# A change to a kernel

A Trainium2 kernel in raw Bass. Each change is traced through the code before it is run; then its result is given, and at the end why.

## The inputs

From the reference program:

~~~python
kernel_name = 'mk_seq_preln_d1_jaxref_r4_16c52b'
_drawn_inputs = setup_inputs
def setup_inputs(seed: int=0):
    np.random.seed(seed)
    _w = jnp.asarray
    def _L0_attn_setup():
        import jax, jax.numpy as jnp
        import numpy as np
        B, N, D = (2, 512, 256)
        H, DH = (16, 64)
        SOFTCLAMP = 50.0
        SCALE = DH ** (-0.5)
        key = jax.random.key(seed)
        ks = jax.random.split(key, 5)
        std = D ** (-0.5)
        return {'x': jax.random.normal(ks[0], (B, N, D), dtype=jnp.float32), 'Wq': jax.random.normal(ks[1], (H * DH, D), dtype=jnp.float32) * std, 'Wk': jax.random.normal(ks[2], (H * DH, D), dtype=jnp.float32) * std, 'Wv': jax.random.normal(ks[3], (H * DH, D), dtype=jnp.float32) * std, 'Wo': jax.random.normal(ks[4], (D, H * DH), dtype=jnp.float32) * std}
    _L0_attn_in = _L0_attn_setup()
    def _L0_ffn_setup():
        import jax, jax.numpy as jnp
        import numpy as np
        D, FF, E, K = (256, 256, 8, 2)
        B, S = (4, 256)
        def _gelu(x):
            return jax.nn.gelu(x, approximate=False)
        key = jax.random.key(seed)
        ks = jax.random.split(key, 12)
        s = 0.02
        return {'x': jax.random.normal(ks[0], (B, S, D), jnp.float32), 'gate_w': jax.random.normal(ks[1], (D, E), jnp.float32) * s, 'gate_b': jnp.zeros((E,), jnp.float32), 'sw1': jax.random.normal(ks[2], (D, FF), jnp.float32) * s, 'sb1': jnp.zeros((FF,), jnp.float32), 'sw2': jax.random.normal(ks[3], (FF, D), jnp.float32) * s, 'sb2': jnp.zeros((D,), jnp.float32), 'w1': jax.random.normal(ks[4], (E, D, FF), jnp.float32) * s, 'b1': jnp.zeros((E, FF), jnp.float32), 'w2': jax.random.normal(ks[5], (E, FF, D), jnp.float32) * s, 'b2': jnp.zeros((E, D), jnp.float32)}
    _L0_ffn_in = _L0_ffn_setup()
    _d = {'L0_attn_x': _L0_attn_in['x'], 'L0_attn_Wq': _L0_attn_in['Wq'], 'L0_attn_Wk': _L0_attn_in['Wk'], 'L0_attn_Wv': _L0_attn_in['Wv'], 'L0_attn_Wo': _L0_attn_in['Wo'], 'L0_ffn_gate_w': _L0_ffn_in['gate_w'], 'L0_ffn_gate_b': _L0_ffn_in['gate_b'], 'L0_ffn_sw1': _L0_ffn_in['sw1'], 'L0_ffn_sb1': _L0_ffn_in['sb1'], 'L0_ffn_sw2': _L0_ffn_in['sw2'], 'L0_ffn_sb2': _L0_ffn_in['sb2'], 'L0_ffn_w1': _L0_ffn_in['w1'], 'L0_ffn_b1': _L0_ffn_in['b1'], 'L0_ffn_w2': _L0_ffn_in['w2'], 'L0_ffn_b2': _L0_ffn_in['b2']}
    _x0 = _d['L0_attn_x']
    _d['L0_attn_x'] = jax.random.normal(jax.random.fold_in(jax.random.key(seed), 1), (16, 512, 256), dtype=_x0.dtype)
    del _x0
    return _d
def setup_inputs(seed=0):
    import zlib
    import numpy as np
    out = dict(_drawn_inputs(seed))
    spreads = {'L0_ffn_gate_b': (0.0, 0.521),
     'L0_ffn_sb1': (0.0, 0.536),
     'L0_ffn_sb2': (0.0, 0.1),
     'L0_ffn_b1': (0.0, 0.8),
     'L0_ffn_b2': (0.0, 0.332)}
    factors = {'L0_ffn_w1': 4.301, 'L0_ffn_w2': 4.011}
    for name, (base, spread) in spreads.items():
        noise = np.random.default_rng([zlib.crc32(name.encode()), seed]).standard_normal(out[name].shape)
        drawn = base * np.exp(spread * noise) if base else spread * noise
        out[name] = jnp.asarray(drawn.astype(out[name].dtype))
    for name, factor in factors.items():
        out[name] = (out[name] * factor).astype(out[name].dtype)
    return out
~~~

## The kernel

This version passes the check below. Parts that the changes do not touch are left out, as marked.

~~~python
from contextlib import ExitStack
import concourse.bass as bass
from concourse import mybir
F32 = mybir.dt.float32
F32R = mybir.dt.float32r
I32 = mybir.dt.int32
ALU = mybir.AluOpType
ACT = mybir.ActivationFunctionType
AX = mybir.AxisListType
P = 128
D = 256
DC = D // P
NSEQ, N = 16, 512
NT = N // P
TOKENS = NSEQ * N
H, DH = 16, 64
PAIRS = H // 2
QUAD = 4
QD = P // QUAD
PROBS = 4
HD = H * DH
FF = 256
FC = FF // P
E = 8
K = 2
SOFTCLAMP = 50.0
SCALE = DH ** -0.5
EPS = 1e-5
RSQRT_GUESS = float(0x5F3759DF)
NEWTON = 3
LN_STEPS = 4 + 3 * NEWTON
SCORE_UNITS = [[(0, 0)], [(1, 0), (3, N - P)], [(2, 0)]]
UNIT_COLS = [N, N, N // 2]
REGION = TOKENS + P
IDLE_ROW = E * REGION
ROWS = IDLE_ROW + P
GOES_TO, WEIGHT = (D + 3, 0), (D + 2, 1)
TOKEN, BASE = 2, D + 4
FIRST, SECOND = slice(TOKEN, BASE + D), slice(0, TOKEN + D)
ROW = BASE + D
FIRST_ROW, SECOND_ROW = D + 2 + D, TOKEN + D
NOWHERE = 1 << 20
TILES = TOKENS // P + E - 1
FULL = TOKENS // P - E + 1
XIN, YOUT, BATCH = 12, 4, 8
def ring_plan():
    def scores(i, p):
        return [("scores", i, p, u) for u in UNIT_ORDER]
    units = [("turn1", 0, 0, 0), ("qk", 0, 0, 0)]
    for i in range(NSEQ):
        for p in range(PAIRS):
            units += scores(i, p)
            if p + 1 < PAIRS:
                units += [("qk", i, p + 1, 0)]
            elif i + 1 < NSEQ:
                units += [("qk", i + 1, 0, 0)]
            if (i, p) == COUNT_FIRST:
                units += [("pos", i - 1, 0, 0)]
            if i >= 1 and p in FFN_UNITS:
                units += [(kind, i - 1, 0, 0) for kind in FFN_UNITS[p]]
            if i + 1 < NSEQ and p == 6:
                units += [("turn1", i + 1, 0, 0)]
            if p in V_UNITS:
                units += [("v", i, t, 0) for t in V_UNITS[p]]
            if i >= 1 and p in LATE_UNITS and (i, p) != COUNT_FIRST:
                units += [(LATE_UNITS[p], i - 1, 0, 0)]
    units += [(kind, NSEQ - 1, 0, 0) for kind in LAST_UNITS]
    return units
UNIT_ORDER = (2, 0, 1)
V_UNITS = {1: (0, 1, 2), 2: (3,)}
FFN_UNITS = {4: ("turn2",), 5: ("gate", "hidden"), 7: ("out",)}
LATE_UNITS = {5: "logits", 7: "pos"}
COUNT_FIRST = (NSEQ - 1, PAIRS - 1)
LAST_UNITS = ["turn2", "gate", "logits", "hidden", "pos", "out"]
RING = ring_plan()
AT = {unit: n for n, unit in enumerate(RING)}
EMPTIED_BY_ACT = ("scores", "v", "hidden")
EMPTIED = []
for unit in RING:
    by_act, by_dve = EMPTIED[-1] if EMPTIED else (0, 0)
    EMPTIED.append((by_act + 1, by_dve) if unit[0] in EMPTIED_BY_ACT else (by_act, by_dve + 1))
def block_program(nc, x, wqT, wkT, wvT, woT, gate_w, gate_b_rows, w1s, w1, w2s, w2,
                  b1s_cols, b2_rows, bias_cols, out):
    first = nc.dram_tensor("first", (ROWS, FIRST_ROW), F32).ap()
    second = nc.dram_tensor("second", (ROWS, SECOND_ROW), F32).ap()
    base = nc.dram_tensor("base", (ROWS, D), F32).ap()
    with ExitStack() as ctx:
        def sb(name, shape, dt=F32, stack=ctx):
            return stack.enter_context(nc.sbuf_tensor(name, shape, dt))
        def ps(name, shape):
            return ctx.enter_context(nc.psum_tensor(name, shape, F32))
        def sem(name):
            return ctx.enter_context(nc.semaphore(name))
        GATE = DC * E
        sizes = {"w_k": DC * HD, "w_q": DC * HD, "w_v": DC * HD, "w_o": PAIRS * D,
                 "w_1": GATE + DC * FF, "w_2": FC * D}
        with ExitStack() as arena:
            w_e1 = [sb(f"w_e1{s}", [P, DC, E * FF], F32R, arena) for s in ("h", "l")]
            w_e2 = [sb(f"w_e2{s}", [P, FC, E * D], F32R, arena) for s in ("h", "l")]
        with ExitStack() as arena:
            sb("under_e1_raw", [P, DC, E * FF], F32, arena)
            raw_e1 = sb("raw_e1", [P, DC, E * FF], F32, arena)
            sb("under_e2_raw", [P, FC, E * D], F32, arena)
            raw_e2 = sb("raw_e2", [P, FC, E * D], F32, arena)
        with ExitStack() as arena:
            raw = {}
            for name, n in sizes.items():
                sb(f"under_{name}_raw", [P, n], F32, arena)
                raw[name] = sb(f"{name}_raw", [P, n], F32, arena)
        split = {name: [sb(f"{name}{s}", [P, n], F32R) for s in ("h", "l")] for name, n in sizes.items()}
        w_k, w_q, w_v = ([w[:, :].rearrange("p (c f) -> p c f", c=DC) for w in split[name]]
                         for name in ("w_k", "w_q", "w_v"))
# ... lines 113 to 117 left out
        b1s = sb("b1s", [P, FC])
        gate_b = sb("gate_b", [E, 1])
        ident = sb("ident", [P, P])
        ones = sb("ones", [P, P])
        ones_r = sb("ones_r", [P, P], F32R)
        bias_of = sb("bias_of", [P, P], F32R)
        earlier = sb("earlier", [P, P], F32R)
        lower = sb("lower", [P, E, E])
        token_ids = sb("token_ids", [P, NT], I32)
        tile_no = sb("tile_no", [P, 1])
        region = sb("region", [P, K, E])
        weights_at = sb("weights_at", [P, K, E])
        with ExitStack() as under:
            gelu = sb("gelu", [P, FC, N], F32, under)
        x2T = [sb(f"x2T{s}", [P, DC, N], F32R) for s in ("h", "l")]
        hT = [x2T[1], x2T[0]]
        row = sb("row", [P, NT, ROW])
        gateT = sb("gateT", [E, N])
        table_call = sb("table_call", [P, 1])
        b_rows = sb("b_rows", [P, E * D], F32R)
        BIAS = E * D // P
        bias_raw = sb("bias_raw", [P, BIAS + D // P])
        bias_part = [sb(f"bias_{s}", [P, BIAS + D // P], F32R) for s in ("h", "l")]
        ln = {}
        for k in (1, 2):
            ln[k] = {"stats": sb(f"stats{k}", [P, NT, 6]), "mean_var": sb(f"mean_var{k}", [P, NT, 2])}
            for name in ("var_eps", "minus_half", "rstd", "newton"):
                ln[k][name] = sb(f"{name}{k}", [P, NT, 1])
        logit = sb("logit", [P, NT, E])
        norm1 = sb("norm1", [P, NT, 1])
        prob8 = sb("prob8", [P, NT, E])
        greater = sb("greater", [P, NT, E, E])
        equal = sb("equal", [P, NT, E, E])
        rank = sb("rank", [P, NT, E])
        chosen = sb("chosen", [P, K, NT, E], F32R)
        place = sb("place", [P, K, NT, E])
        taken = sb("taken", [P, K, NT + 1, E])
        totals_of = sb("totals_of", [P, K, NT, E])
        slots = sb("slots", [P, K, NT, 1])
        slot_ids = sb("slot_ids", [P, K, NT], I32)
        waiting = sb("waiting", [P, K, E])
        tiles_of = sb("tiles_of", [P, K, 2, E])
        starts = sb("starts", [P, K, 2, E])
        ends = sb("ends", [P, K, 2, E])
        before = equal[:, 0:2 * K, :, :]
        mine = sb("mine", [P, K, 2, E])
        found = sb("found", [P, 3, K, 2, E])
        looked_up = sb("looked_up", [P, 3, K, 1])
        table_cols = sb("table_cols", [P, 2, K])
        table = sb("table", [2 * K, P], I32)
        pad_at = sb("pad_at", [P, K, E], I32)
        with ExitStack() as arena:
            x_next = sb("x_next", [P, NT, D], F32, arena)
            x_res = sb("x_res", [P, NT, D], F32, arena)
            xnT = [sb(f"xnT{s}", [P, DC, N], F32R, arena) for s in ("h", "l")]
            v = sb("v", [P, NT, HD], F32, arena)
            kT = sb("kT", [P, 2, N], F32R, arena)
            oT = [sb(f"oT{s}", [P, N], F32R, arena) for s in ("h", "l")]
            weighed = sb("weighed", [P, N], F32, arena)
            probs = [[sb(f"prob{k}{u}", [P, 2, UNIT_COLS[u]], F32, arena) for u in range(3)]
                     for k in reversed(range(PROBS))][::-1]
            key_sum = [sb(f"key_sum{k}", [P, 2, N - P], F32, arena) for k in range(2)]
            norm = sb("norm", [P, N], F32, arena)
            qT = sb("qT", [P, 2, N], F32R, arena)
            q_lo = sb("q_lo", [P, 2, N], F32R, arena)
        with ExitStack() as arena:
            xin = [sb(f"xin{k}", [P, ROW], F32, arena) for k in range(XIN)]
            xinT = [[sb(f"xinT{k}{s}", [P, DC, P], F32R, arena) for s in ("h", "l")] for k in range(2)]
            act_out = [sb(f"act_out{k}", [P, FF], F32, arena) for k in range(2)]
            actT = [[sb(f"actT{k}{s}", [P, FC, P], F32R, arena) for s in ("h", "l")] for k in range(2)]
            y_out = [sb(f"y_out{k}", [P, D], F32, arena) for k in range(YOUT)]
            pad = sb("pad", [P, ROW], F32, arena)
            b2_of = sb("b2_of", [P, E * D], F32, arena)
        head_rows = [slice(0, DH), slice(DH, P)]
        earlier_f = norm[:, 0:P]
        ring = [ps(f"ring{k}", [P, 2, N]) for k in range(2)]
        acc = ps("acc", [P, 2, N])
        bank_o = ps("bank_o", [P, N])
        bank_d = ps("bank_d", [P, N])
        acc_tiles = acc[:, :, :].rearrange("p b (t d) -> p b t d", d=D)
        small_loaded = sem("small_loaded")
        hi_split = sem("hi_split")
        lo_split = sem("lo_split")
        v_split = sem("v_split")
        const_ready = sem("const_ready")
        const2_ready = sem("const2_ready")
        xnext_loaded = sem("xnext_loaded")
        xres_loaded = sem("xres_loaded")
        experts_loaded = [sem(f"experts_loaded{k}") for k in range(2)]
        ring_full = sem("ring_full")
        act_emptied = sem("act_emptied")
        dve_emptied = sem("dve_emptied")
        k_projected = sem("k_projected")
        qk_hi = sem("qk_hi")
        k_lo = sem("k_lo")
        exp_done = sem("exp_done")
        masked = sem("masked")
        sum_steps = sem("sum_steps")
        valued = sem("valued")
        den_done = sem("den_done")
        inverted = sem("inverted")
        zeroed = sem("zeroed")
        o_steps = sem("o_steps")
        projected = sem("projected")
        xn_hi = sem("xn_hi")
        x2_hi = sem("x2_hi")
        xn_ready = sem("xn_ready")
        x2n_ready = sem("x2n_ready")
        ln_steps = {1: sem("ln1_steps"), 2: sem("ln2_steps")}
        residual_added = sem("residual_added")
        gate_exp = sem("gate_exp")
        gate_steps = sem("gate_steps")
        chosen_ready = sem("chosen_ready")
        h_steps = sem("h_steps")
        slot_steps = sem("slot_steps")
        first_sent = sem("first_sent")
        second_sent = sem("second_sent")
        e_hi = sem("e_hi")
        e_lo = sem("e_lo")
        bias_split = sem("bias_split")
        bias_placed = sem("bias_placed")
        pad_ready = sem("pad_ready")
        pad_known = sem("pad_known")
        idle_padded = sem("idle_padded")
        later_padded = sem("later_padded")
        table_turned = sem("table_turned")
        cols_ready = sem("cols_ready")
        ones_copied = sem("ones_copied")
        lo_first = sem("lo_first")
        table_steps = sem("table_steps")
        table_ready = sem("table_ready")
        padded = sem("padded")
        b2_loaded = sem("b2_loaded")
        b2_added = sem("b2_added")
        xin_loaded = [sem(f"xin_loaded{k}") for k in range(XIN)]
        base_loaded = [sem(f"base_loaded{k}") for k in range(XIN)]
        turned = sem("turned")
        in_hi = sem("in_hi")
        in_lo = sem("in_lo")
# ... lines 257 to 262 left out
        y_ready = sem("y_ready")
        sent = [sem(f"sent{k}") for k in range(YOUT)]
        def rows(a):
            return a.rearrange("(c p) f -> p c f", p=P)
        def cols(name, a, b, src):
            return raw[name][:, a:b].rearrange("p (a b) -> p a b", b=src.shape[2]), src
# ... lines 269 to 273 left out
            cols("w_1", 0, GATE, rows(gate_w)),
            cols("w_1", GATE, GATE + DC * FF, rows(w1s)),
            cols("w_2", 0, FC * D, rows(w2s)),
        ]
        loaded = [sem(f"loaded{k}") for k in range(len(loads))]
        parts = [("w_k", 0), ("w_q", 1), ("w_o", 3), ("w_1", 5), ("w_2", 6)]
        x_tiles = x.rearrange("s (t p) d -> s p t d", p=P)
        out_rows = out.rearrange("s n d -> (s n) d")
        def tile_list():
            return [(k, j) for k in range(K) for j in range(TILES)]
        TILE = tile_list()
        LATER_SPLIT = {2: 2, 3: 3, 4: 4}
        SLOT_STEPS = NT + 5
        block = ctx.enter_context(nc.Block())
        @block.sync
        def _(sp):
            sp.dma_start(x_next[:, :, :], x_tiles[0]).then_inc(xnext_loaded, 16)
            for k, (dst, src) in enumerate(loads):
                sp.dma_start(dst, src).then_inc(loaded[k], 16)
                if k == 3:
                    sp.dma_start(bias_raw[:, :], bias_cols).then_inc(small_loaded, 16)
                    sp.dma_start(b1s[:, :], b1s_cols).then_inc(small_loaded, 16)
                    sp.dma_start(gate_b[:, :], gate_b_rows).then_inc(small_loaded, 16)
            sp.wait_ge(pad_ready, 2)
            sp.dma_start(first[IDLE_ROW:ROWS, :], pad[:, FIRST]).then_inc(idle_padded, 16)
            sp.dma_start(second[IDLE_ROW:ROWS, :], pad[:, SECOND]).then_inc(idle_padded, 16)
            sp.dma_start(base[IDLE_ROW:ROWS, :], pad[:, BASE:]).then_inc(idle_padded, 16)
            sp.wait_ge(bias_split, 2)
            sp.wait_ge(const2_ready, 1)
            for m, part in enumerate(bias_part):
                sp.dma_start(b_rows[m:m + 1, :].bitcast(F32), part[:, 0:BIAS].bitcast(F32)).then_inc(bias_placed, 16)
                sp.dma_start(sb2_rows[m:m + 1, :].bitcast(F32), part[:, BIAS:].bitcast(F32)).then_inc(bias_placed, 16)
            for i in range(NSEQ):
                if i + 1 < NSEQ:
                    sp.wait_ge(ring_full, AT["turn1", i, 0, 0] + 1)
                    sp.dma_start(x_next[:, :, :], x_tiles[i + 1]).then_inc(xnext_loaded, 16)
                if i >= 1:
                    sp.wait_ge(residual_added, i)
                sp.dma_start(x_res[:, :, :], x_tiles[i]).then_inc(xres_loaded, 16)
            def load_experts(k, dst, src):
                for c in range(DC):
                    sp.dma_start(dst[:, c, :].rearrange("p (e f) -> p e f", e=E),
                                 src.rearrange("e (c p) f -> c p e f", p=P)[c]).then_inc(experts_loaded[k], 16)
            def rows_from(where, cells):
                return nc.values_load_multi_w_load_instructions(
                    where, engines=(mybir.EngineType.SP,), min_val=0, max_val=IDLE_ROW,
                    skip_runtime_bounds_check_because="counts of at most 8192 tokens in a region, or the idle block")[1]
            sp.wait_ge(ring_full, AT["qk", NSEQ - 1, PAIRS - 1, 0] + 1)
            load_experts(0, raw_e1, w1)
            sp.wait_ge(projected, NSEQ * PAIRS)
            load_experts(1, raw_e2, w2)
            sp.dma_start(b2_of[:, :], b2_rows).then_inc(b2_loaded, 16)
            sp.wait_ge(pad_known, 1)
            sp.wait_ge(pad_ready, 4)
            pad_rows = rows_from(pad_at[0:1, :, :].rearrange("p k e -> p (k e)"), K * E)
            sp.wait_ge(first_sent, NSEQ * NT * 16)
            sp.wait_ge(idle_padded, 16 * 3)
            sp.wait_ge(table_ready, 1)
            def load_base(n):
                sp.dma_start(xin[n % XIN][:, BASE:],
                             base[bass.ds(tile_rows[n], P), :]).then_inc(base_loaded[n % XIN], 16)
            LAG = 2
            tile_rows = {}
            for n, (k, j) in enumerate(TILE):
                if j % BATCH == 0:
                    loaded_rows = rows_from(table[k:k + 1, j:j + BATCH], BATCH)
                    tile_rows.update({n + m: row for m, row in enumerate(loaded_rows) if j + m < TILES})
                if n == XIN:
                    for e in range(E):
                        sp.dma_start(first[bass.ds(pad_rows[e], P), :], pad[:, FIRST]).then_inc(padded, 16)
                if n == FULL:
                    sp.wait_ge(padded, 16 * E)
                    for e in range(E):
                        row = pad_rows[E + e]
                        sp.dma_start(second[bass.ds(row, P), :], pad[:, SECOND]).then_inc(later_padded, 16)
                        sp.dma_start(base[bass.ds(row, P), :], pad[:, BASE:]).then_inc(later_padded, 16)
                if n == TILES:
                    sp.wait_ge(second_sent, NSEQ * NT * 16)
                    sp.wait_ge(later_padded, 16 * 2 * E)
                if n >= XIN:
                    sp.wait_ge(sent[(n - XIN) % YOUT], 16 * ((n - XIN) // YOUT + 1))
                at = xin[n % XIN]
                if k == 0:
                    sp.dma_start(at[:, FIRST], first[bass.ds(tile_rows[n], P), :]).then_inc(xin_loaded[n % XIN], 16)
                else:
                    sp.dma_start(at[:, SECOND],
                                 second[bass.ds(tile_rows[n], P), :]).then_inc(xin_loaded[n % XIN], 16)
                if n == TILES + LAG:
                    for m in range(YOUT):
                        sp.wait_ge(sent[m], 16 * len([t for t in range(TILES) if t % YOUT == m]))
                if n >= TILES + LAG:
                    load_base(n - LAG)
            for n in range(len(TILE) - LAG, len(TILE)):
                load_base(n)
            for m in range(YOUT):
                sp.wait_ge(sent[m], 16 * len([t for t in range(len(TILE)) if t % YOUT == m]))
        @block.gpsimd
        def _(pool):
            nc.gpsimd.memset(ident[:, :], 0.0)
            nc.gpsimd.memset(ones[:, :], 1.0)
            nc.gpsimd.memset(earlier_f, 1.0)
            def clear_pad():
                nc.gpsimd.memset(pad[:, :], 0.0).then_inc(pad_ready, 1)
            def finish_pad():
                nc.gpsimd.iota(pad[:, GOES_TO[0]:GOES_TO[0] + 1].bitcast(I32), [[0, 1]], base=NOWHERE,
                               channel_multiplier=0)
                nc.gpsimd.iota(pad[:, GOES_TO[1]:GOES_TO[1] + 1].bitcast(I32), [[0, 1]], base=NOWHERE,
                               channel_multiplier=0).then_inc(pad_ready, 1)
            clear_pad()
            nc.gpsimd.memset(lower[:, :, :], 1.0)
            nc.gpsimd.memset(q_lo[:, :, :].bitcast(F32), 0.0)
            nc.gpsimd.memset(sb2_rows[:, :].bitcast(F32), 0.0).then_inc(const_ready, 1)
            pool.wait_ge(const_ready, 1)
            nc.gpsimd.affine_select(out=ident[:, :], in_=ident[:, :], compare_op=ALU.not_equal, fill=1.0,
                                    base=0, pattern=[[-1, P]], channel_multiplier=1).then_inc(const_ready, 1)
            nc.gpsimd.affine_select(out=lower[:, :, :], in_=lower[:, :, :], compare_op=ALU.is_gt, fill=0.0,
                                    base=0, pattern=[[1, E], [-1, E]], channel_multiplier=0)
            nc.gpsimd.affine_select(out=earlier_f, in_=earlier_f, compare_op=ALU.is_gt, fill=0.0,
                                    base=0, pattern=[[1, P]], channel_multiplier=-1)
            nc.gpsimd.iota(token_ids[:, :], [[P, NT]], base=0, channel_multiplier=1)
            nc.gpsimd.iota(tile_no[:, :], [[0, 1]], base=0, channel_multiplier=1,
                           allow_small_or_imprecise_dtypes=True)
            nc.gpsimd.iota(region[:, :, :], [[0, K], [REGION, E]], base=0, channel_multiplier=0,
                           allow_small_or_imprecise_dtypes=True)
            nc.gpsimd.iota(weights_at[:, :, :], [[0, K], [D, E]], base=0, channel_multiplier=0,
                           allow_small_or_imprecise_dtypes=True)
            pool.wait_ge(pad_ready, 1)
            finish_pad()
            nc.gpsimd.memset(b_rows[:, :].bitcast(F32), 0.0)
            nc.gpsimd.memset(bias_of[:, :].bitcast(F32), 0.0).then_inc(zeroed, 1)
            pool.wait_ge(zeroed, 1)
            nc.gpsimd.memset(bias_of[0:QD, :].bitcast(F32), 1.0).then_inc(zeroed, 1)
            pool.wait_ge(zeroed, 2)
            nc.gpsimd.iota(taken[:, :, 0, :], [[0, K], [REGION, E]], base=0, channel_multiplier=0,
                           allow_small_or_imprecise_dtypes=True).then_inc(const2_ready, 1)
            def send_second(i):
                pool.wait_ge(x2n_ready, i + 1)
                pool.wait_ge(slot_steps, (i + 1) * SLOT_STEPS)
                for t in range(NT):
                    nc.gpsimd.indirect_dma_start(
                        out=second[:, :], out_offset=bass.IndirectOffsetOnAxis(ap=slot_ids[:, 1, t:t + 1], axis=0),
                        in_=row[:, t, SECOND], in_offset=None, bounds_check=IDLE_ROW - 1,
                        oob_is_err=False).then_inc(second_sent, 16)
            def send_first(i):
                pool.wait_ge(slot_steps, (i + 1) * SLOT_STEPS)
                pool.wait_ge(dve_emptied, EMPTIED[AT["out", i, 0, 0]][1])
                for t in range(NT):
                    nc.gpsimd.indirect_dma_start(
                        out=first[:, :], out_offset=bass.IndirectOffsetOnAxis(ap=slot_ids[:, 0, t:t + 1], axis=0),
                        in_=row[:, t, FIRST], in_offset=None, bounds_check=IDLE_ROW - 1,
                        oob_is_err=False).then_inc(first_sent, 16)
            def mask(i, p):
                g = i * PAIRS + p
                for n, u in enumerate(UNIT_ORDER):
                    pool.wait_ge(exp_done, 3 * g + n + 1)
                    for _, at in SCORE_UNITS[u]:
                        diag = probs[p % PROBS][u][:, :, at:at + P]
                        last = nc.gpsimd.affine_select(out=diag, in_=diag, compare_op=ALU.is_ge, fill=0.0,
                                                       base=0, pattern=[[0, 2], [1, P]],
                                                       channel_multiplier=-1)
                    last.then_inc(masked, 1)
# ... lines 435 to 469 left out
            finish_pad()
            send_first(NSEQ - 1)
            send_second(NSEQ - 1)
            for n, (k, j) in enumerate(TILE):
                pool.wait_ge(y_ready, n + 1)
                goes = xin[n % XIN][:, GOES_TO[k]:GOES_TO[k] + 1].bitcast(I32)
                if k == 0:
                    nc.gpsimd.indirect_dma_start(
                        out=base[:, :], out_offset=bass.IndirectOffsetOnAxis(ap=goes, axis=0),
                        in_=y_out[n % YOUT][:, :], in_offset=None, bounds_check=IDLE_ROW - 1,
                        oob_is_err=False).then_inc(sent[n % YOUT], 16)
                else:
                    nc.gpsimd.indirect_dma_start(
                        out=out_rows, out_offset=bass.IndirectOffsetOnAxis(ap=goes, axis=0),
                        in_=y_out[n % YOUT][:, :], in_offset=None, bounds_check=TOKENS - 1,
                        oob_is_err=False).then_inc(sent[n % YOUT], 16)
        @block.scalar
        def _(act):
            def split_hi(k):
                name, load = parts[k]
                act.wait_ge(loaded[load], 16)
                if load == 5:
                    act.wait_ge(loaded[4], 16)
                nc.scalar.copy(split[name][0][:, :], raw[name][:, :]).then_inc(hi_split, 1)
            def filled(*unit):
                n = AT[unit]
                act.wait_ge(ring_full, n + 1)
                return ring[n % 2]
            def copy_xn_hi(i):
                slot = filled("turn1", i, 0, 0)
                nc.scalar.copy(xnT[0][:, :, :], slot[:, :, :]).then_inc(xn_hi, 1)
            def copy_v(i, t):
                slot = filled("v", i, t, 0)
                nc.scalar.copy(v[:, t, :], slot[:, :, :].rearrange("p a n -> p (a n)")).then_inc(act_emptied, 1)
            def clamp(i, p, u):
                slot = filled("scores", i, p, u)
                nc.scalar.activation(probs[p % PROBS][u][:, :, :], slot[:, :, 0:UNIT_COLS[u]],
                                     ACT.Tanh, scale=SCALE / SOFTCLAMP).then_inc(act_emptied, 1)
            def exponentiate(i, p, u):
                cols = probs[p % PROBS][u][:, :, :]
                act.wait_ge(act_emptied, EMPTIED[AT["scores", i, p, u]][0])
                nc.scalar.activation(cols, cols, ACT.Exp, scale=SOFTCLAMP).then_inc(exp_done, 1)
            def copy_qk_hi(i, p, meanwhile=None):
                n = AT["qk", i, p, 0]
                slot, done = ring[n % 2], 3 * (i * PAIRS + p)
                act.wait_ge(k_projected, i * PAIRS + p + 1)
                for h, r in enumerate(head_rows):
                    last = nc.scalar.copy(kT[r, h, :], slot[r, 1, :])
                last.then_inc(qk_hi, 1)
                act.wait_ge(ring_full, n + 1)
                for h, r in enumerate(head_rows):
                    last = nc.scalar.copy(qT[r, h, :], slot[r, 0, :])
                last.then_inc(qk_hi, 1)
                if meanwhile is not None:
                    meanwhile()
                act.wait_ge(qk_hi, done + 2)
                for h, r in enumerate(head_rows):
                    last = nc.scalar.copy(qT[head_rows[1 - h], h, :], qT[r, h, :].bitcast(F32))
                last.then_inc(qk_hi, 1)
            def copy_x2_hi(i):
                slot = filled("turn2", i, 0, 0)
                nc.scalar.copy(x2T[0][:, :, :], slot[:, :, :]).then_inc(x2_hi, 1)
            def hidden_gelu(i):
                slot = filled("hidden", i, 0, 0)
                for f in range(FC):
                    last = nc.scalar.activation(gelu[:, f, :], slot[:, f, :], ACT.Gelu, bias=b1s[:, f:f + 1])
                last.then_inc(act_emptied, 1)
                nc.scalar.activation(table_call[:, :], ones[:, 0:1], ACT.Exp)
            def exp_gate(i):
                act.wait_ge(dve_emptied, EMPTIED[AT["logits", i, 0, 0]][1])
                nc.scalar.activation(logit[:, :, :], logit[:, :, :], ACT.Exp).then_inc(gate_exp, 1)
            def split_experts(part):
                src = (raw_e1, raw_e2)[part]
                dst = (w_e1, w_e2)[part][0]
                act.wait_ge(experts_loaded[part], 16 * DC)
                for c in range(DC):
                    for half in (slice(0, E * FF // 2), slice(E * FF // 2, E * FF)):
                        nc.scalar.copy(dst[:, c, half], src[:, c, half]).then_inc(e_hi, 1)
            EXP_FIRST = (4, 5, 7)
            split_hi(0)
            split_hi(1)
            copy_xn_hi(0)
            copy_qk_hi(0, 0)
            act.wait_ge(small_loaded, 16 * 3)
            for i in range(NSEQ):
                for p in range(PAIRS):
                    clamp(i, p, 2)
                    exponentiate(i, p, 2)
                    if i >= 1 and p == 6:
                        exp_gate(i - 1)
                    clamp(i, p, 0)
                    clamp(i, p, 1)
                    exponentiate(i, p, 0)
                    if p in EXP_FIRST:
                        exponentiate(i, p, 1)
                    def meanwhile():
                        if p == 4 and i >= 1:
                            copy_x2_hi(i - 1)
                        if p == 6 and i + 1 < NSEQ:
                            copy_xn_hi(i + 1)
                    if p + 1 < PAIRS:
                        copy_qk_hi(i, p + 1, meanwhile)
                    elif i + 1 < NSEQ:
                        copy_qk_hi(i + 1, 0)
                    if p not in EXP_FIRST:
                        exponentiate(i, p, 1)
                    if i == 0 and p in LATER_SPLIT:
                        split_hi(LATER_SPLIT[p])
                    if p in V_UNITS:
                        if i >= 1:
                            act.wait_ge(valued, i * PAIRS)
                        for t in V_UNITS[p]:
                            copy_v(i, t)
                    if i >= 1 and p == 5:
                        hidden_gelu(i - 1)
            act.wait_ge(ring_full, AT["qk", NSEQ - 1, PAIRS - 1, 0] + 1)
            split_experts(0)
            copy_x2_hi(NSEQ - 1)
            act.wait_ge(projected, NSEQ * PAIRS)
            exp_gate(NSEQ - 1)
            hidden_gelu(NSEQ - 1)
            split_experts(1)
            def in_high(n):
                act.wait_ge(turned, n + 1)
                if n >= 2:
                    act.wait_ge(h_full, n - 1)
                bank = (bank_o, bank_d)[n % 2]
                nc.scalar.copy(xinT[n % 2][0][:, :, :],
                               bank[:, 0:D].rearrange("p (c t) -> p c t", c=DC)).then_inc(in_hi, 1)
            def activate(n):
                act.wait_ge(h_full, n + 1)
                if n >= 2:
                    act.wait_ge(h_turned, n - 1)
                nc.scalar.activation(act_out[n % 2][:, :], ring[0][:, n % 2, 0:FF], ACT.Gelu).then_inc(h_done, 1)
            def act_high(n):
                act.wait_ge(h_turned, n + 1)
                if n >= 2:
                    act.wait_ge(y_full, n - 1)
                nc.scalar.copy(actT[n % 2][0][:, :, :],
                               ring[1][:, n % 2, 0:FF].rearrange("p (c t) -> p c t", c=FC)).then_inc(act_hi, 1)
# ... lines 610 to 620 left out
        def _(dve):
            def split_lo(k):
                name, _ = parts[k]
                dve.wait_ge(hi_split, k + 1)
                nc.vector.tensor_tensor(split[name][1][:, :], raw[name][:, :],
                                        split[name][0][:, :].bitcast(F32), ALU.subtract).then_inc(lo_split, 1)
            def split_lo_part(k, part):
                name, _ = parts[k]
                dve.wait_ge(hi_split, k + 1)
                hi, lo, src = (w[:, :].rearrange("p (c f) -> p c f", c=DC)[:, :, part]
                               for w in (split[name][0], split[name][1], raw[name]))
                return nc.vector.tensor_tensor(lo, src, hi.bitcast(F32), ALU.subtract)
            def layernorm_stats(which, src):
                for t in range(NT):
                    last = nc.vector.bn_stats(ln[which]["stats"][:, t, :], src[:, t, :])
                last.then_inc(ln_steps[which], 1)
# ... lines 637 to 660 left out
            def layernorm_apply(which, i, dst, src, ready):
                b = ln[which]
                dve.wait_ge(ln_steps[which], (i + 1) * LN_STEPS)
                for t in range(NT):
                    last = nc.vector.tensor_scalar(dst[:, t, :], src[:, t, :], b["mean_var"][:, t, 0:1],
                                                   b["rstd"][:, t, :], ALU.subtract, ALU.mult)
                last.then_inc(ready, 1)
            def empty_turned1(i):
                slot = ring[AT["turn1", i, 0, 0] % 2]
                dve.wait_ge(xn_hi, i + 1)
                nc.vector.tensor_tensor(xnT[1][:, :, :], slot[:, :, :], xnT[0][:, :, :].bitcast(F32),
                                        ALU.subtract).then_inc(dve_emptied, 1)
            def empty_turned2(i):
                slot = ring[AT["turn2", i, 0, 0] % 2]
                dve.wait_ge(x2_hi, i + 1)
                nc.vector.tensor_tensor(x2T[1][:, :, :], slot[:, :, :], x2T[0][:, :, :].bitcast(F32),
                                        ALU.subtract).then_inc(dve_emptied, 1)
# ... lines 678 to 689 left out
            def invert_sums(i, c):
                g, quad = i * PAIRS + c, (i * PAIRS + c) // 2
                if g >= 1:
                    dve.wait_ge(o_steps, 3 * g - 2)
                dve.wait_ge(den_done, quad + 1)
                nc.vector.reciprocal(norm[:, :], bank_d[:, :]).then_inc(inverted, 1)
# ... lines 696 to 705 left out
            def split_values(i, c):
# ... lines 707 to 712 left out
                nc.vector.tensor_tensor(oT[1][:, :], weighed[:, :], oT[0][:, :].bitcast(F32),
                                        ALU.subtract).then_inc(o_steps, 1)
            stream = row[:, :, BASE:]
            def add_attention(i):
                dve.wait_ge(xres_loaded, 16 * (i + 1))
# ... lines 718 to 726 left out
            def normalise_rows(i):
                if i >= 1:
                    dve.wait_ge(second_sent, i * NT * 16)
                layernorm_apply(2, i, row[:, :, TOKEN:TOKEN + D], stream, x2n_ready)
            def empty_gate(i):
                n = AT["gate", i, 0, 0]
                dve.wait_ge(ring_full, n + 1)
                nc.vector.tensor_scalar(gateT[:, :], ring[n % 2][0:E, 0, :], gate_b[:, :], None,
                                        ALU.add).then_inc(dve_emptied, 1)
            def split_hidden(i):
                dve.wait_ge(act_emptied, EMPTIED[AT["hidden", i, 0, 0]][0])
                nc.vector.tensor_copy(hT[0][:, :, :], gelu[:, :, :]).then_inc(h_steps, 1)
                dve.wait_ge(h_steps, 2 * i + 1)
                nc.vector.tensor_tensor(hT[1][:, :, :], gelu[:, :, :], hT[0][:, :, :].bitcast(F32),
                                        ALU.subtract).then_inc(h_steps, 1)
            GATE_STEPS = 8
            def empty_logits(i):
                n = AT["logits", i, 0, 0]
                gates = ring[n % 2][:, 0, 0:NT * E].rearrange("p (t e) -> p t e", t=NT)
                dve.wait_ge(ring_full, n + 1)
                nc.vector.tensor_reduce(norm1[:, :, :], gates, AX.X, ALU.max).then_inc(gate_steps, 1)
                dve.wait_ge(gate_steps, i * GATE_STEPS + 1)
                nc.vector.tensor_tensor(logit[:, :, :], gates, norm1[:, :, :].to_broadcast([P, NT, E]),
                                        ALU.subtract).then_inc(dve_emptied, 1)
            def choose(i):
                step = [1]
                def then(ins):
                    step[0] += 1
                    ins.then_inc(gate_steps, 1)
                    dve.wait_ge(gate_steps, i * GATE_STEPS + step[0])
# ... lines 757 to 775 left out
            def empty_pos(i):
                n = AT["pos", i, 0, 0]
                slot = ring[n % 2]
                ahead = slot[:, 0, 0:K * NT * E].rearrange("p (k t e) -> p k t e", k=K, t=NT)
                totals = slot[:, 1, 0:K * NT * E].rearrange("p (k t e) -> p k t e", k=K, t=NT)
                dve.wait_ge(ring_full, n + 1)
                nc.vector.tensor_copy(place[:, :, :, :], ahead)
                nc.vector.tensor_copy(totals_of[:, :, :, :], totals).then_inc(dve_emptied, 1)
            def place_tokens(i):
                step = [0]
                def then(ins):
                    step[0] += 1
                    ins.then_inc(slot_steps, 1)
                    dve.wait_ge(slot_steps, i * SLOT_STEPS + step[0])
# ... lines 790 to 802 left out
                nc.vector.tensor_copy(slot_ids[:, :, :], slots[:, :, :, 0])
                nc.vector.tensor_copy(row[:, :, GOES_TO[0]:GOES_TO[0] + 1].bitcast(I32), slots[:, 1, :, :])
                then(nc.vector.tensor_tensor(place[:, :, :, :], chosen[:, :, :, :].bitcast(F32),
                                             prob8[:, None, :, :].to_broadcast([P, K, NT, E]), ALU.mult))
                nc.vector.tensor_scalar(row[:, :, GOES_TO[1]:GOES_TO[1] + 1].bitcast(I32), token_ids[:, :, None],
                                        float(i * N), None, ALU.add)
                nc.vector.tensor_reduce(row[:, :, WEIGHT[0]:WEIGHT[0] + 1], place[:, 0, :, :], AX.X, ALU.add)
                then(nc.vector.tensor_reduce(row[:, :, WEIGHT[1]:WEIGHT[1] + 1], place[:, 1, :, :], AX.X, ALU.add))
                assert step[0] == SLOT_STEPS
            def add_shared(i):
# ... lines 813 to 835 left out
            dve.wait_ge(const2_ready, 1)
            nc.vector.tensor_copy(ones_r[:, :], ones[:, :])
            nc.vector.tensor_copy(earlier[:, :], earlier_f).then_inc(ones_copied, 1)
            for i in range(NSEQ):
# ... lines 840 to 897 left out
            def split_experts_lo(k, pieces):
                src, dst = (raw_e1, raw_e2)[k], (w_e1, w_e2)[k]
                for n in pieces:
                    c, half = n // 2, slice(n % 2 * E * FF // 2, (n % 2 + 1) * E * FF // 2)
                    dve.wait_ge(e_hi, 4 * k + n + 1)
                    nc.vector.tensor_tensor(dst[1][:, c, half], src[:, c, half],
                                            dst[0][:, c, half].bitcast(F32), ALU.subtract).then_inc(e_lo, 1)
# ... lines 905 to 925 left out
            def then(ins):
                step[0] += 1
                ins.then_inc(table_steps, 1)
                dve.wait_ge(table_steps, step[0])
# ... lines 930 to 972 left out
            def in_low(n):
                dve.wait_ge(in_hi, n + 1)
                bank = (bank_o, bank_d)[n % 2]
                nc.vector.tensor_tensor(xinT[n % 2][1][:, :, :], bank[:, 0:D].rearrange("p (c t) -> p c t", c=DC),
                                        xinT[n % 2][0][:, :, :].bitcast(F32), ALU.subtract).then_inc(in_lo, 1)
            def act_low(n):
                dve.wait_ge(act_hi, n + 1)
                nc.vector.tensor_tensor(actT[n % 2][1][:, :, :],
                                        ring[1][:, n % 2, 0:FF].rearrange("p (c t) -> p c t", c=FC),
                                        actT[n % 2][0][:, :, :].bitcast(F32), ALU.subtract).then_inc(act_lo, 1)
            weights_at_tile = {}
            def add_bias(n):
                k, j = TILE[n]
                if j % BATCH == 0:
                    starts_at = nc.values_load_multi_w_load_instructions(
                        table[K + k:K + k + 1, j:j + BATCH], engines=(mybir.EngineType.DVE,), min_val=0,
                        max_val=(E - 1) * D,
                        skip_runtime_bounds_check_because="an expert's number below 8 times 256, or zero")[1]
                    weights_at_tile.update({n + m: at for m, at in enumerate(starts_at) if j + m < TILES})
                dve.wait_ge(xin_loaded[n % XIN], 16 * (n // XIN + 1))
                if k == 1:
                    dve.wait_ge(base_loaded[n % XIN], 16 * (n // XIN + 1 - len([m for m in range(TILES) if m % XIN == n % XIN])))
                tokens = xin[n % XIN]
                nc.vector.scalar_tensor_tensor(tokens[:, BASE:], b2_of[:, bass.ds(weights_at_tile[n], D)],
                                               tokens[:, WEIGHT[k]:WEIGHT[k] + 1], tokens[:, BASE:], ALU.mult,
                                               ALU.add).then_inc(b2_added, 1)
            def weigh(n):
                k, j = TILE[n]
                dve.wait_ge(y_full, n + 1)
                dve.wait_ge(b2_added, n + 1)
                if n >= YOUT:
                    dve.wait_ge(sent[n % YOUT], 16 * (n // YOUT))
                tokens = xin[n % XIN]
                nc.vector.scalar_tensor_tensor(y_out[n % YOUT][:, :], acc[:, n % 2, 0:D],
                                               tokens[:, WEIGHT[k]:WEIGHT[k] + 1], tokens[:, BASE:], ALU.mult, ALU.add).then_inc(y_ready, 1)
            count = len(TILE)
            dve.wait_ge(table_ready, 1)
# ... lines 1010 to 1023 left out
        def _(pe):
# ... lines 1025 to 1044 left out
            def turn_tokens(slot, src):
                for c in range(DC):
                    for t in range(NT):
                        last = pe.transpose(slot[:, c, t * P:(t + 1) * P], src[:, t, c * P:(c + 1) * P],
                                            ident[:, :])
                last.then_inc(ring_full, 1)
            def turn1(i):
                slot = slot_for("turn1", i, 0, 0)
                pe.wait_ge(xn_ready, i + 1)
                turn_tokens(slot, x_next[:, :, :])
# ... lines 1055 to 1082 left out
            def scores(i, p, u):
                slot = slot_for("scores", i, p, u)
                g = i * PAIRS + p
                if u == UNIT_ORDER[0]:
                    pe.wait_ge(k_lo, g + 1)
                    pe.wait_ge(qk_hi, 3 * g + 3)
                tiles = [(slice(j * P, N), slice(j * P, (j + 1) * P), slice(at, at + N - j * P))
                         for j, at in SCORE_UNITS[u]]
                for k, (q, keys, to) in enumerate(tiles):
                    for h in range(2):
                        pe.matmul(slot[:, h, to], kT[:, h, keys], qT[:, h, q], start=k == 0, stop=False)
                if u == UNIT_ORDER[0]:
                    pe.wait_ge(dve_emptied, EMPTIED[AT["qk", i, p, 0]][1])
                for k, (q, keys, to) in enumerate(tiles):
                    for h in range(2):
                        last = pe.matmul(slot[:, h, to], kT[:, h, keys], q_lo[:, h, q], start=False,
                                         stop=k == len(tiles) - 1)
                last.then_inc(ring_full, 1)
# ... lines 1101 to 1117 left out
            def denominators(i, quad):
# ... lines 1119 to 1122 left out
                for h in range(QUAD):
                    pe.matmul(bank_d[h * QD:(h + 1) * QD, 0:P], ones[:, 0:QD],
                              probs[(2 * quad + h // 2) % PROBS][0][:, h % 2, 0:P], start=True, stop=True)
                pe.wait_ge(sum_steps, 3 * (2 * g + 1) + 3)
                for h in range(QUAD):
                    last = pe.matmul(bank_d[h * QD:(h + 1) * QD, P:N], ones[:, 0:QD],
                                     key_sum[h // 2][:, h % 2, :], start=True, stop=True)
                last.then_inc(den_done, 1)
# ... lines 1131 to 1145 left out
            def project_out(i, p):
                g = i * PAIRS + p
                if p == 0 and i >= 1:
                    pe.wait_ge(residual_added, i)
                pe.wait_ge(o_steps, 3 * g + 2)
                token_product(acc_tiles, [oT], [[w[:, p, :] for w in w_o]], p == 0, p == PAIRS - 1,
                              (o_steps, 3 * g + 3)).then_inc(projected, 1)
            def turn2(i):
                slot = slot_for("turn2", i, 0, 0)
                pe.wait_ge(x2n_ready, i + 1)
                turn_tokens(slot, row[:, :, TOKEN:TOKEN + D])
            def gate(i):
                slot = slot_for("gate", i, 0, 0)
                pe.wait_ge(x2_hi, i + 1)
                pe.wait_ge(lo_split, len(parts))
                product([(slot[:, 0, :], [([w[:, c * E:c * E + P] for w in w_g],
                                           [a[:, c, :] for a in x2T]) for c in range(DC)])], True, True,
                        (dve_emptied, EMPTIED[AT["turn2", i, 0, 0]][1])).then_inc(ring_full, 1)
            def hidden(i):
                slot = slot_for("hidden", i, 0, 0)
                product([(slot[:, f, :], [([w[:, c, f * P:(f + 1) * P] for w in w_1],
                                           [a[:, c, :] for a in x2T]) for c in range(DC)])
                         for f in range(FC)], True, True).then_inc(ring_full, 1)
            def turn_logits(i):
                slot = slot_for("logits", i, 0, 0)
                pe.wait_ge(dve_emptied, EMPTIED[AT["gate", i, 0, 0]][1])
                for t in range(NT):
                    last = pe.transpose(slot[:, 0, t * E:(t + 1) * E], gateT[:, t * P:(t + 1) * P],
                                        ident[0:E, 0:E])
                last.then_inc(ring_full, 1)
# ... lines 1176 to 1185 left out
            def count_earlier(i):
                slot = slot_for("pos", i, 0, 0)
                pe.wait_ge(chosen_ready, i + 1)
                flags = chosen[:, :, :, :].rearrange("p k t e -> p (k t e)")
                pe.matmul(slot[:, 0, 0:K * NT * E], earlier[:, :], flags, start=True, stop=True)
                pe.matmul(slot[:, 1, 0:K * NT * E], ones_r[:, :], flags, start=True, stop=True).then_inc(ring_full, 1)
# ... lines 1192 to 1195 left out
            MIDDLE = {4: turn2, 5: gate, 7: shared_out}
            LATE = {5: turn_logits, 7: count_earlier}
# ... lines 1198 to 1267 left out
            def turn_in(n):
                pe.wait_ge(xin_loaded[n % XIN], 16 * (n // XIN + 1))
                if n >= 2:
                    pe.wait_ge(in_lo, n - 1)
                bank = (bank_o, bank_d)[n % 2]
                for c in range(DC):
                    last = pe.transpose(bank[:, c * P:(c + 1) * P], xin[n % XIN][:, TOKEN + c * P:TOKEN + (c + 1) * P],
                                        ident[:, :])
                last.then_inc(turned, 1)
            def expert_product(dst, tokens, weights, layer, at, lo_ready):
                for c in range(DC):
                    pe.matmul(dst, tokens[0][:, c, :], weights[0][:, c, bass.ds(at, D)], start=c == 0, stop=False)
                    pe.matmul(dst, tokens[0][:, c, :], weights[1][:, c, bass.ds(at, D)], start=False, stop=False)
                if layer == 0:
                    pe.matmul(dst, bias_of[:, :], b_rows[:, bass.ds(at, D)], start=False, stop=False)
                pe.wait_ge(*lo_ready)
                for c in range(DC):
                    last = pe.matmul(dst, tokens[1][:, c, :], weights[0][:, c, bass.ds(at, D)], start=False,
                                     stop=c == DC - 1)
                return last
            weights_at_tile = {}
            def load_weights_of(n):
                k, j = TILE[n]
                starts_at = nc.values_load_multi_w_load_instructions(
                    table[K + k:K + k + 1, j:j + BATCH], engines=(mybir.EngineType.PE,), min_val=0,
                    max_val=(E - 1) * D,
                    skip_runtime_bounds_check_because="an expert's number below 8 times 256, or zero")[1]
                weights_at_tile.update({n + m: at for m, at in enumerate(starts_at) if j + m < TILES})
            def expert_hidden(n):
                if TILE[n][1] % BATCH == 0:
                    load_weights_of(n)
                pe.wait_ge(in_hi, n + 1)
# ... lines 1300 to 1311 left out
            def expert_out(n):
                pe.wait_ge(act_hi, n + 1)
                if n >= 2:
                    pe.wait_ge(y_ready, n - 1)
                expert_product(acc[:, n % 2, 0:D], actT[n % 2], w_e2, 1, weights_at_tile[n],
                               (act_lo, n + 1)).then_inc(y_full, 1)
# ... lines 1318 to 1334 left out
_OUT = "out_dram"
def kernel(L0_attn_x, L0_attn_Wq, L0_attn_Wk, L0_attn_Wv, L0_attn_Wo, L0_ffn_gate_w, L0_ffn_gate_b,
# ... lines 1337 to 1340 left out
    def laid(a):
        return np.ascontiguousarray(a)
    def in_chunks(a):
        return laid(a.reshape(H // QUAD, QUAD, DH // QD, QD, D).transpose(0, 2, 1, 3, 4).reshape(HD, D))
# ... lines 1345 to 1361 left out
    args = [nc.dram_tensor(f"in_{k}", a.shape, mybir.dt.from_np(a.dtype), kind="ExternalInput").ap()
            for k, a in arrays.items()]
    out = nc.dram_tensor(_OUT, (NSEQ, N, D), F32, kind="ExternalOutput").ap()
# ... lines 1365 to 1368 left out
~~~

## The check

Each version is built for the chip and then run in the instruction-level simulator with its race detector on. The run must end, and the outputs must be finite and agree with the reference within bounds. A version can fail by a data race, a semaphore race, a deadlock, NaN or inf, wrong values, a read of memory that it has not written, or a refusal by the build. The simulator fills memory that was never written with NaN and refuses most reads of bytes that still belong to an earlier tile.

## Change 1, to the kernel above

~~~diff
--- before.py
+++ after.py
@@ -42,7 +42,7 @@
 NOWHERE = 1 << 20
 TILES = TOKENS // P + E - 1
 FULL = TOKENS // P - E + 1
-XIN, YOUT, BATCH = 12, 4, 8
+XIN, YOUT, BATCH = 18, 4, 8
 def ring_plan():
     def scores(i, p):
         return [("scores", i, p, u) for u in UNIT_ORDER]
@@ -182,11 +182,11 @@
             q_lo = sb("q_lo", [P, 2, N], F32R, arena)
         with ExitStack() as arena:
             xin = [sb(f"xin{k}", [P, ROW], F32, arena) for k in range(XIN)]
+            pad = sb("pad", [P, ROW], F32, arena)
             xinT = [[sb(f"xinT{k}{s}", [P, DC, P], F32R, arena) for s in ("h", "l")] for k in range(2)]
             act_out = [sb(f"act_out{k}", [P, FF], F32, arena) for k in range(2)]
             actT = [[sb(f"actT{k}{s}", [P, FC, P], F32R, arena) for s in ("h", "l")] for k in range(2)]
             y_out = [sb(f"y_out{k}", [P, D], F32, arena) for k in range(YOUT)]
-            pad = sb("pad", [P, ROW], F32, arena)
             b2_of = sb("b2_of", [P, E * D], F32, arena)
         head_rows = [slice(0, DH), slice(DH, P)]
         earlier_f = norm[:, 0:P]
@@ -338,15 +338,15 @@
                 if j % BATCH == 0:
                     loaded_rows = rows_from(table[k:k + 1, j:j + BATCH], BATCH)
                     tile_rows.update({n + m: row for m, row in enumerate(loaded_rows) if j + m < TILES})
-                if n == XIN:
-                    for e in range(E):
-                        sp.dma_start(first[bass.ds(pad_rows[e], P), :], pad[:, FIRST]).then_inc(padded, 16)
+                e, turn = divmod(n - XIN, 4)
+                if 0 <= e < E and turn == 0:
+                    sp.dma_start(first[bass.ds(pad_rows[e], P), :], pad[:, FIRST]).then_inc(padded, 16)
+                if 0 <= e < E and turn == 2:
+                    row = pad_rows[E + e]
+                    sp.dma_start(second[bass.ds(row, P), :], pad[:, SECOND]).then_inc(later_padded, 16)
+                    sp.dma_start(base[bass.ds(row, P), :], pad[:, BASE:]).then_inc(later_padded, 16)
                 if n == FULL:
                     sp.wait_ge(padded, 16 * E)
-                    for e in range(E):
-                        row = pad_rows[E + e]
-                        sp.dma_start(second[bass.ds(row, P), :], pad[:, SECOND]).then_inc(later_padded, 16)
-                        sp.dma_start(base[bass.ds(row, P), :], pad[:, BASE:]).then_inc(later_padded, 16)
                 if n == TILES:
                     sp.wait_ge(second_sent, NSEQ * NT * 16)
                     sp.wait_ge(later_padded, 16 * 2 * E)
@@ -534,7 +534,8 @@
                 for f in range(FC):
                     last = nc.scalar.activation(gelu[:, f, :], slot[:, f, :], ACT.Gelu, bias=b1s[:, f:f + 1])
                 last.then_inc(act_emptied, 1)
-                nc.scalar.activation(table_call[:, :], ones[:, 0:1], ACT.Exp)
+                if i < NSEQ - 1:
+                    nc.scalar.activation(table_call[:, :], ones[:, 0:1], ACT.Exp)
             def exp_gate(i):
                 act.wait_ge(dve_emptied, EMPTIED[AT["logits", i, 0, 0]][1])
                 nc.scalar.activation(logit[:, :, :], logit[:, :, :], ACT.Exp).then_inc(gate_exp, 1)
~~~

### Trace

1. The diff in order.
   - `XIN` goes 12 to 18. This touches the `xin` buffers, `xin_loaded`, `base_loaded`, every `% XIN` and `n >= XIN`.
   - `pad` moves to sit directly after `xin` in the late arena, shifting `xinT`, `act_out`, `actT` and `y_out`.
   - The pad writes to `first`, `second` and `base` are spread over trips of the SP loop; the wait on `padded` stays at `FULL`.
   - The dummy Exp into `table_call` is skipped for the last sequence.

2. Space, per partition. `ROW` = 260 + 256 = 516 floats = 2064 B. The late arena now has its 18 `xin` 2080 B apart, to 37424, `pad` at 37440 to 39504, `xinT` to 43616, `act_out` to 45664, `actT` to 49760, `y_out` to 53856, `b2_of` to 62048. The attention arena on the same bytes is 8192 (`x_next`, `x_res`), `xnT` to 16384, `v` to 32768, `kT` to 36864, `oT` to 40960, `weighed` to 43008, `probs` to 83968, and ends at 100352. The larger arena sets the peak, so the peak is unchanged.

3. New semaphores: twelve. The printed list, with 36 for `xin_loaded` and `base_loaded`, comes to roughly 115 including the unseen few. The Trainium skill's overview gives 256 per NeuronCore, of which some are reserved, and the count leaves room.

4. Do the larger `xin` buffers overwrite live attention data? `xin[17]` is at 35360 to 37424, over `kT` and the start of `oT[0]`. SP loads tiles only after `sp.wait_ge(projected, NSEQ * PAIRS)`, `first_sent` at its full count, and `table_ready`. The last `projected` increment rides on the last product that reads `oT`; scores and values of pair 7 precede it by data. `x_res` feeds the residual stream, whose rows are inside `first_sent`. Those bytes are dead by then.

5. Does moved `b2_of` (53856 to 62048) hit live `probs`? The buffers are created with k = 3 first, at 43008 to 53248, then k = 2 to 63488, so `b2_of` lies in the k = 2 set, last used by pair 6. Its DMA follows `projected` 128. The denominators of the final quad, which need the key sums, feed `inverted`, then `weighed`, then projection. Both read paths close before the DMA. `xinT`, `act_out`, `actT` and `y_out` are written only after `turned`, `h_full`, `h_turned` and `y_full`, all downstream of a loaded tile.

6. `pad` is used twice, so its new bytes need a look at both ends. It was at 39296 to 41360 (`oT[1]` and `weighed`) and is now at 37440 to 39504 (`oT[0]` and `oT[1]`). At the start Pool clears it and SP sends three idle blocks from it. Could the first write of `oT[0]` overtake those DMAs? The old layout needed protection from the first write of `weighed`, and `oT[0]` is derived from `weighed` one `o_steps` count later, so protection at `weighed` also precedes `oT[0]`. The guarding wait itself is in lines not printed.

7. For the second clear, the instruction is in the left-out Pool lines. Old bytes included `oT[1]`, whose final reader is the low part of `project_out`, gated by `(o_steps, 3 * g + 3)` and completed with `projected`. The high part, reading `oT[0]`, is issued earlier in the same product; matmuls complete in program order per the Trainium skill's TensorE page. A guard sufficient for `oT[1]` is sufficient for `oT[0]`.

8. Buffer reuse. Trip 18 waits `sent[0]` at 16, tile 0's scatter. Trip 19 waits `sent[1]` at 16. Trip 60 waits for tile 42: `sent[2]` at 16 x 11. Trip 141 waits for tile 123: `sent[3]` at 16 x 31. Can a later scatter fill such a count early? `weigh(m + 4)` waits for the full count of tile m before writing its `y_out`, so one scatter per `sent` slot is in flight.

9. Base counts. `TILES` = 71. For n = 71, slot 17 was used by 17, 35, 53: the wait is 16 x (3 + 1 - 3) = 16. For n = 72, slot 0 was used by 0, 18, 36, 54: 16 x (5 - 4) = 16. For n = 141, slot 15: 141 // 18 + 1 = 8, minus 4 first-pass tiles (15, 33, 51, 69) = 4, and slot 15 serves tiles 87, 105, 123, 141 in the second pass. That agrees.

10. Can SP stall the others? At n = 73 it waits for all 71 first-pass scatters, with tiles 0 to 72 already issued; the printed per-tile steps of those scatters need nothing further from SP. The DVE loop order at 1010 to 1023 is unseen, but this point depends on `TILES + LAG`, not on `XIN`.

11. Pad trips. `divmod(n - 18, 4)` for n = 0 gives (-5, 2), and e < 0 is rejected; n = 17 gives (-1, 3). n = 18 gives (0, 0), n = 20 gives (0, 2), n = 46 gives (7, 0), n = 48 gives (7, 2), n = 50 gives e = 8, rejected. There are eight sends to `first` and sixteen to `second` and `base`. `padded` reaches 128 from sends issued before n = 57; `later_padded` reaches 256 before the wait at n = 71. `pad_rows` is now last used at 48 instead of 57.

12. Can a tile below 57 read a `first` row not yet padded? `FULL` = 64 - 8 + 1 = 57 is the least number of full tiles with eight experts. The passing version already read tiles before its pad wait at 57, and the wait remains there. Full tiles end below each region's count; pads begin at the count, and `REGION` = 8192 + 128 keeps 128 rows inside the region. The rows are disjoint.

13. Earlier pads of `second` and `base` are the subtlest ordering. At n = 20 SP has waited only for scatters of tiles 0 to 2, while later `base` scatters and perhaps `send_second(15)` are in flight. Do they meet? Scatter targets are assigned slots below each final count; `pad_rows[E + e]`, known after `pad_known`, starts at that count. Padding rows of the first pass carry `NOWHERE` = 1 << 20, above `IDLE_ROW - 1`, and are dropped. The old pads at n = 57 also overlapped scatters of tiles past 45, with the same disjoint rows. Readers of `second` follow both waits at 71; readers of `base` follow the `sent` waits at 73 too.

14. The skipped Exp writes only `table_call`, has no increment, and no printed line reads the result. `exp_gate(NSEQ - 1)` is issued before `hidden_gelu(NSEQ - 1)`; later printed ACT work is copies and Gelu. Values do not depend on it.

15. `row` in the SP body was already a local name there, so moving its assignment breaks no printed use of the outer tensor.

16. Weighing: no certain fault appears. The riskiest access is the early pad DMA into `base` and `second` beside Pool's scatters, closed by disjoint rows from `pad_rows[E + e]` and by `sp.wait_ge(later_padded, 16 * 2 * E)` before any reader. Residual doubt lies in the unseen guards around `pad`. The forecast is that the version should pass.

Verdict before the run: it passes the check (chance of passing: 88 in 100).

### Result

The version passed the check. It also gave the right result on a Trainium2 chip.

## Why change 1 passed

A near version failed with a data race:

~~~text
RaceCondition: Single-core race (core 0)
WRITE(prob20) without proper synchronization with prior op READ(pad) that updates idle_padded to 16, but this WRITE only waited on idle_padded >= 0. The prior op is SDMA packets on HWDGE queue of SP (qSPDynamicHW) engines 0,1,2,3,4,5,6,7,8,9,10,11,12,13,14,15 (#11 on engine 0).
Prior Instruction I-64 :  SP DMACopy wait:S[pad_ready]>=2 out=[dt.float32@first_set+34211840:[[514, 128], [1, 514]]] in=[dt.float32@pad_set+2:[[516, 128], [1, 514]]] queue=qSPDynamicHW mode=Copy oob_is_err=True cce_op=AluOpType.bypass single_packet=False ant_dge_precooked=True  update:S[idle_padded]+=16
[cut]
~~~

From that version to this one:

~~~diff
--- before.py
+++ after.py
@@ -43,5 +43,5 @@
 TILES = TOKENS // P + E - 1
 FULL = TOKENS // P - E + 1
-XIN, YOUT, BATCH = 20, 4, 8
+XIN, YOUT, BATCH = 18, 4, 8
 def ring_plan():
     def scores(i, p):
@@ -183,9 +183,9 @@
         with ExitStack() as arena:
             xin = [sb(f"xin{k}", [P, ROW], F32, arena) for k in range(XIN)]
+            pad = sb("pad", [P, ROW], F32, arena)
             xinT = [[sb(f"xinT{k}{s}", [P, DC, P], F32R, arena) for s in ("h", "l")] for k in range(2)]
             act_out = [sb(f"act_out{k}", [P, FF], F32, arena) for k in range(2)]
             actT = [[sb(f"actT{k}{s}", [P, FC, P], F32R, arena) for s in ("h", "l")] for k in range(2)]
             y_out = [sb(f"y_out{k}", [P, D], F32, arena) for k in range(YOUT)]
-            pad = sb("pad", [P, ROW], F32, arena)
             b2_of = sb("b2_of", [P, E * D], F32, arena)
         head_rows = [slice(0, DH), slice(DH, P)]
~~~

The fragile place is the early use of `pad`: SP sends three idle blocks from it while attention starts on the same bytes.

In this version `pad` follows the 18 `xin` buffers at 37440 to 39504 B, over `oT[0]` (36864 to 38912) and `oT[1]` (38912 to 40960). The kernel before the change had it at 39296 to 41360, over `oT[1]` and `weighed`. That kernel passed, so the first write of `weighed` was ordered after the sends, and `oT` is made from `weighed`. The wait itself is likely in left-out DVE lines.

The near version, with `XIN` 20 and `pad` after `y_out`, puts it at 55936 to 58000. `prob20` lies at 53248 to 57344. The message names exactly READ(pad) by the idle-block DMA against WRITE(prob20), which waited on `idle_padded` >= 0. The first writer in the code is `clamp(0, 2, 0)` on ACT, which waits only on `ring_full`; the message does not show the writer's engine.

By the layout, both edits bear on this. With 18 buffers and `pad` left after `y_out` it would lie at 51776 to 53840, over `prob32` (51200 to 53248) and the first 592 bytes of `prob20`. With 20 buffers and `pad` moved after `xin` it would lie at 41600 to 43664, over `weighed` and the first 656 bytes of `prob30`. Neither was run.

The deciding rule, from the message and the code: an engine's write over bytes that a DMA reads must be ordered after that DMA's completion.

The trace in hindsight. The forecast was right. Step 6 decided it: it placed `pad` over `oT` and argued from the protection at `weighed`. It rested on left-out lines, as did step 7 for the second clear; the pass settles both for the simulator, and the chip gave the right result. Step 16 ranked the scatter rows above this risk.

Step 10, "with tiles 0 to 72 already issued": the load of tile 73 precedes the `TILES + LAG` wait, so 0 to 73. Step 13, "only for scatters of tiles 0 to 2": the pad sends at n = 20 precede that trip's `sent` wait, so tiles 0 and 1. Step 13, "tiles past 45": by the same order, past 44. None changes the finding.

To carry over. When a change resizes or reorders buffers that share bytes with an earlier phase, compute the new range of any buffer that is also used early, and find for each early-phase tensor now under it the wait that orders its first write after the DMAs reading the buffer.
